# A change to a kernel

A Trainium2 kernel in raw Bass. Each change is traced through the code before it is run; then its result is given, and at the end why.

## The kernel

This version passes the check below. Parts that the changes do not touch are left out, as marked.

~~~python
import concourse.bass as bass
from concourse import mybir
from contextlib import ExitStack
F32 = mybir.dt.float32
BF16 = mybir.dt.bfloat16
I32 = mybir.dt.int32
ALU = mybir.AluOpType
ACT = mybir.ActivationFunctionType
AX = mybir.AxisListType
P = 128
B, T, D = 2, 1024, 256
KT = D // P
NB, NS = 4, 32
GT = 256
NG = T // GT
GN = B * GT
TILES = GN // P
CH = 16
NCH = T // CH
GCH = GT // CH
RING = 2 * CH
ROUND = P
NIB, BETA, KEEP, VNEG, WPREV = range(5)
NCOEF = 5
KROW = 2 * NS + 1
LN_EPS = 1e-5
TINY_GATE = 1e30
# ... lines 28 to 30 left out
HF = P // HD
# ... lines 32 to 39 left out
BLK = 16
# ... lines 41 to 44 left out
class Links:
    def __init__(self, eng, sem, per=0, base=0):
        self.eng, self.sem, self.per, self.base, self.k = eng, sem, per, base, 0
    def __call__(self, ins, passed=None):
# ... lines 49 to 57 left out
class Room:
    def __init__(self, nc, ctx, stage):
        self.nc, self.ctx, self.stage = nc, ctx, stage
        self.sems = []
    def sb(self, name, shape, dt=F32):
        return self.ctx.enter_context(self.nc.sbuf_tensor(f"{self.stage}_{name}", shape, dt))
    def ps(self, name, shape):
        return self.ctx.enter_context(self.nc.psum_tensor(f"{self.stage}_{name}", shape, F32))
    def sem(self, name):
        self.sems.append(self.ctx.enter_context(self.nc.semaphore(f"{self.stage}_{name}")))
        return self.sems[-1]
    def clear_sems(self):
# ... lines 70 to 74 left out
def constants(nc, ident, ones, blockmask, headmask, shift, corner, qmask):
    with ExitStack() as ctx:
        room = Room(nc, ctx, "cst")
        filled, made = room.sem("filled"), room.sem("made")
        ctx.callback(room.clear_sems)
        block = ctx.enter_context(nc.Block())
        @block.gpsimd
        def _(pool):
            pool.memset(ident[:, :], 0.0).then_inc(filled, 1)
            pool.memset(ones[:, :], 1.0).then_inc(filled, 1)
            pool.memset(blockmask[:, :], 1.0).then_inc(filled, 1)
            pool.memset(headmask[:, :, :], 1.0).then_inc(filled, 1)
# ... lines 87 to 100 left out
            pool.affine_select(out=qmask[:, :], in_=qmask[:, :], compare_op=ALU.is_ge, fill=0.0,
                               base=0, pattern=[[-NS, 4]], channel_multiplier=1).then_inc(made, 1)
            pool.wait_ge(made, 6)
            pool.affine_select(out=qmask[:, :], in_=qmask[:, :], compare_op=ALU.is_ge, fill=0.0,
                               base=NS - 1, pattern=[[NS, 4]], channel_multiplier=-1).then_inc(made, 1)
            pool.affine_select(out=blockmask[:, :], in_=blockmask[:, :], compare_op=ALU.is_ge, fill=0.0,
                               base=HD - 1, pattern=[[HD, HF]], channel_multiplier=-1).then_inc(made, 1)
# ... lines 108 to 115 stand in the diff
        sb, sem = room.sb, room.sem
        win, wkr, wq4 = sb("win", [P, KT, D]), sb("wkr", [P, KT, NKR]), sb("wq4", [P, KT, P])
# ... lines 118 to 127 stand in the diff
        cmp, ceq, rank, us = (sb("cmp", [P, TILES, NB, NB]), sb("ceq", [P, TILES, NB, NB]), sb("rank", [P, TILES, NB]),
                                  sb("us", [P, TILES]))
        uw3 = sb("uw3", [P, B, 3, NB])
        wide_w, wide_gate = sb("wide_w", [P, TILES, NB, NS]), sb("wide_gate", [P, TILES, NB, NS])
# ... lines 132 to 138 stand in the diff
        lg_ready, lex_ready, uw_ready, spread = sem("lg_ready"), sem("lex_ready"), sem("uw_ready"), sem("spread")
# ... lines 140 to 146 stand in the diff
        def _(sp):
            for dst, src in ((win, w_inT), (wkr, w_krT), (wq4, w_q4T), (wv, w_vT), (wbeta, w_betaT)):
                sp.dma_start(dst[:, :, :], src.rearrange("(k p) c -> p k c", p=P)).then_inc(loaded, 16)
            sp.dma_start(bbeta[:, :], b_beta).then_inc(loaded, 16)
            def load(g):
# ... lines 152 to 179 stand in the diff
                    for k in range(KT):
# ... lines 181 to 192 stand in the diff
                                       start=(k == 0), stop=(k == KT - 1))
                mm.then_inc(kr_ready, 1)
# ... lines 195 to 204 stand in the diff
                                       start=True, stop=True)
                mm.then_inc(spread, 1)
# ... lines 207 to 232 stand in the diff
            dve.memset(low[:, :, :], 0.0).then_inc(setup, 1)
# ... lines 234 to 243 stand in the diff
                    dve.tensor_copy(kn[:, 2 * h:2 * h + 2, :], pair[:, :, 0:P])
                    ins = dve.tensor_copy(lg[:, 2 * h:2 * h + 2, :], pair[:, :, P:NKR])
                link(ins)
# ... lines 247 to 253 stand in the diff
                link(dve.tensor_reduce(lmx[:, :], lg[:, :, :], AX.X, ALU.max))
                lgn, lgm = bcast(lg[:, :, :], 3, NB), bcast(lg[:, :, :], 2, NB)
                dve.tensor_tensor(cmp[:, :, :, :], lgm, lgn, ALU.is_gt)
                link(dve.tensor_tensor(ceq[:, :, :, :], lgm, lgn, ALU.is_equal))
                link(dve.tensor_tensor(ceq[:, :, :, :], ceq[:, :, :, :], bcast(low[:, :, :], 1, TILES), ALU.mult))
                link(dve.tensor_tensor(cmp[:, :, :, :], cmp[:, :, :, :], ceq[:, :, :, :], ALU.add))
                link(dve.tensor_reduce(rank[:, :, :], cmp[:, :, :, :], AX.X, ALU.add))
                dve.tensor_tensor(lg[:, :, :], lg[:, :, :], bcast(lmx[:, :], 2, NB), ALU.subtract).then_inc(lg_ready, 1)
                dve.wait_ge(ksq_ready, g + 1)
                dve.tensor_reduce(n2[:, :, :], ksq[:, :, :].rearrange("p j (n c) -> p j n c", n=NB), AX.X, ALU.add)\
# ... lines 264 to 271 left out
                link(dve.tensor_reduce(us[:, :].rearrange("p (b h) -> p b h", b=B), cur, AX.X, ALU.add))
                link(dve.tensor_scalar(us[:, :], us[:, :], 1e-8, None, ALU.add))
                link(dve.reciprocal(us[:, :], us[:, :]))
                dve.tensor_tensor(cur, cur, bcast(us[:, :].rearrange("p (b h) -> p b h", b=B), 3, NB), ALU.mult).then_inc(w3_ready, 1)
                dve.wait_ge(w3_ready, g + 1)
                dve.tensor_copy(wide_gate[:, :, :, :], bcast(lex[:, :, :], 3, NS))
                for b in range(B):
                    ins = dve.tensor_copy(wide_w[:, 2 * b:2 * b + 2, :, :], bcast(uw3[:, b, 1:3, :], 3, NS))
                ins.then_inc(uw_ready, 1)
                dve.wait_ge(nrm_ready, g + 1)
# ... lines 282 to 287 stand in the diff
                                  bcast(wprev.rearrange("p (j n) -> p j n", j=TILES), 3, NS), ALU.mult).then_inc(rows_ready, 1)
                dve.tensor_copy(uw3[:, :, 0, :], uw3[:, :, 2, :])
                def steps(kind):
                    return coef[:, :, kind, :, :].rearrange("p c b s -> p b c s")
# ... lines 292 to 300 stand in the diff
                dve.tensor_scalar(steps(KEEP), split(bank[6][:, :]), -1.0, 1.0, ALU.mult, ALU.add)
                link(dve.tensor_copy(wsh[:, :, 1:GT + 1], bank[6][:, :].rearrange("p (b t) -> p b t", b=B)))
                link(dve.tensor_copy(steps(WPREV), wsh[:, :, 0:GT].rearrange("p b (c s) -> p b c s", c=GCH)))
                link(dve.tensor_copy(wsh[:, :, 0], wsh[:, :, GT]))
                dve.tensor_copy(w_last[:, :], wsh[:, :, GT]).then_inc(feat_ready, 1)
# ... lines 306 to 310 left out
class Chain:
    TILES = GT // P
    def __init__(self, room, b, banks):
        self.room, self.b, self.banks = room, b, banks
    def sb(self, name, shape, dt=F32):
        return self.room.sb(f"{name}{self.b}", shape, dt)
    def sem(self, name):
        return self.room.sem(f"{name}{self.b}")
    def y(self, j, bank=3):
# ... lines 320 to 322 left out
    def __call__(self, ins, passed=None):
# ... lines 324 to 331 left out
class Norm:
    LINKS = 3
    def __init__(self, ch, name, src, x, y_ready, half, free=None, bank=3):
        self.ch, self.src, self.x, self.y_ready, self.half, self.free, self.bank = ch, src, x, y_ready, half, free, bank
        self.stats = ch.sb(name + "_stats", [P, CTILES, 6])
        self.mv, self.rstd, self.var = ch.sb(name + "_mv", [P, CTILES, 2]), ch.sb(name + "_rstd", [P, CTILES]), ch.sb(name + "_var", [P, CTILES])
        self.var_ready, self.rstd_ready, self.ready, self.links = (
            ch.sem(name + "_var_ready"), ch.sem(name + "_rstd_ready"), ch.sem(name + "_ready"), ch.sem(name + "_links"))
    def dve(self, dve, g):
        link = ChainLinks(dve, self.links, self.LINKS, g)
# ... lines 342 to 355 left out
        dve.tensor_scalar(self.var[:, :], self.mv[:, :, 1], LN_EPS, None, ALU.add).then_inc(self.var_ready, 1)
# ... lines 357 to 367 left out
class Flip:
    def __init__(self, ch, name, x, x_ready, xT, ident, stride=0):
        self.ch, self.x, self.x_ready, self.xT, self.ident, self.stride = ch, x, x_ready, xT, ident, stride
        self.flipped, self.ready = ch.sem(name + "_flipped"), ch.sem(name + "_ready")
# ... lines 372 to 378 left out
    def act(self, act, g):
        yield
        act.wait_ge(self.flipped, g + 1)
        to = self.xT[:, :, bass.ts(g, GT)] if self.stride else self.xT[:, :, :]
        act.activation(to, self.ch.banks[2][:, :].rearrange("p (k t) -> p k t", k=KT), ACT.Copy).then_inc(self.ready, 1)
class ContextWeights:
    LOADS = 16 * 11
    def __init__(self, room, name, keep_masked, banks, ident, ones, blockmask, headmask):
        self.keep_masked, self.banks = keep_masked, banks
        self.ident, self.ones, self.blockmask, self.headmask = ident, ones, blockmask, headmask
        sb = lambda n, s, dt=F32: room.sb(f"{name}_{n}", s, dt)
        self.w = sb("w", [P, 4, KT, D])
        self.bqk, self.bvo = sb("bqk", [P, 2, KT]), sb("bvo", [1, 2, D])
        self.rough_keys = sb("rough_keys", [P, KT, B, HF, S2], BF16)
        self.keys = sb("keys", [P, KT, B, 2, S2])
        self.vals = sb("vals", [S2, KT, B, QUADS, 2, QUAD])
        self.bias3, self.onesb = sb("bias3", [P, B, S2], BF16), sb("onesb", [P, GT], BF16)
        self.minus = sb("minus", [P, 2 * KT, S2])
    def setup_room(self, room):
        sb, sem = (lambda n, s, dt=F32: room.sb("ctx_" + n, s, dt)), (lambda n: room.sem("ctx_" + n))
        self.ctxT, self.kT, self.v = sb("ctxT", [P, KT, B, S2]), sb("kT", [P, KT, B, S2]), sb("v", [S2, B, D])
        self.mask, self.bias, self.use = sb("mask", [P, B, S2]), sb("bias", [P, B, S2]), sb("use", [P, B, S2])
        self.piece = sb("piece", [P, B, S2], BF16)
        self.nth, self.odd = sb("nth", [P, 2 * KT]), sb("odd", [P, 2])
        self.loaded, self.kv_made, self.k_ready, self.set = sem("loaded"), sem("kv_made"), sem("k_ready"), sem("set")
    def load(self, sp, wq, wk, wv, wo, bq, bk, bv, bo, ctxT, mask):
        for i, w in enumerate((wq, wk, wv, wo)):
            sp.dma_start(self.w[:, i, :, :], w.rearrange("(k p) c -> p k c", p=P)).then_inc(self.loaded, 16)
        for i, b in enumerate((bq, bk)):
            sp.dma_start(self.bqk[:, i, :], b).then_inc(self.loaded, 16)
        for i, b in enumerate((bv, bo)):
            sp.dma_start(self.bvo[:, i, :], b.rearrange("(o c) -> o c", o=1)).then_inc(self.loaded, 16)
        for k in range(KT):
            sp.dma_start(self.ctxT[:, k, :, :], ctxT[k * P:(k + 1) * P, :, :]).then_inc(self.loaded, 16)
        to = self.mask[:, :, :].bitcast(I32) if not self.keep_masked else self.mask[:, :, :]
        sp.dma_start(to, mask.partition_broadcast(P)).then_inc(self.loaded, 16)
    def setup_pe(self, pe):
        pe.wait_ge(self.loaded, self.LOADS)
# ... lines 417 to 434 left out
        link = Links(dve, self.set)
        for ins in self.setup_dve_steps(dve):
            link(ins)
    def setup_dve_steps(self, dve):
        dve.wait_ge(self.loaded, self.LOADS)
# ... lines 440 to 469 left out
class CrossAttention:
    BANK_HEADS = ((0, 6), (6, 12), (12, 16))
    def __init__(self, ch, w):
        self.ch, self.w = ch, w
        sb, sem = (lambda n, s, dt=F32: ch.sb("xa_" + n, s, dt)), (lambda n: ch.sem("xa_" + n))
        self.q, self.qb, self.prob = sb("q", [P, KT, GT]), sb("qb", [P, KT, GT], BF16), sb("prob", [S2, KT, QUADS, 2, GT])
        self.top, self.wide_top, self.topT = sb("top", [P, CTILES, H]), sb("wide_top", [P, CTILES, P]), sb("topT", [P, GT])
        self.rden, self.aT = sb("rden", [P, KT, GT]), sb("aT", [P, KT, GT])
        self.q_made, self.q_ready, self.r_ready, self.r_taken, self.top_ready, self.top_made, self.topT_ready = (
            sem("q_made"), sem("q_ready"), sem("r_ready"), sem("r_taken"), sem("top_ready"), sem("top_made"), sem("topT_ready"))
        self.s_ready, self.p_ready, self.a_made, self.a_ready, self.y_ready, self.links = (
            sem("s_ready"), sem("p_ready"), sem("a_made"), sem("a_ready"), sem("y_ready"), sem("links"))
# ... lines 482 to 546 left out
        for to in (self.qb, self.q):
# ... lines 548 to 561 left out
        link = ChainLinks(dve, self.links, self.LINKS, g)
# ... lines 563 to 582 left out
class EntmaxWeights:
    OT = O1 // P
    LOADS = 16 * 9
    def __init__(self, room, name):
        sb, sem = (lambda n, s: room.sb(f"{name}_{n}", s)), (lambda n: room.sem(f"{name}_{n}"))
        self.proj, self.c = sb("proj", [P, KT, E16]), sb("c", [E16, 2, R])
        self.w1, self.b1, self.o1 = sb("w1", [P, KT, R]), sb("b1", [P, 1]), sb("o1", [P, O1])
        self.w2, self.b2, self.o2 = sb("w2", [P, self.OT, R]), sb("b2", [P, 1]), sb("o2", [P, D])
        self.kk, self.rk, self.runs = sb("kk", [P, E16]), sb("rk", [P, E16]), sb("runs", [P, 2 * B * E16])
        self.loaded, self.set = sem("loaded"), sem("set")
    def load(self, sp, proj, c1, win1, wout1T, c2, win2, wout2T):
        def go(to, src):
            sp.dma_start(to, src).then_inc(self.loaded, 16)
        go(self.proj[:, :, :], proj.rearrange("(k p) c -> p k c", p=P))
        go(self.c[:, 0, :], c1)
        go(self.c[:, 1, :], c2)
        go(self.w1[:, :, :], win1[0:D, :].rearrange("(k p) c -> p k c", p=P))
        go(self.b1[:, :], win1[D:D + 1, :].rearrange("o r -> r o"))
        go(self.o1[:, :], wout1T)
        go(self.w2[:, :, :], win2[0:O1, :].rearrange("(k p) c -> p k c", p=P))
        go(self.b2[:, :], win2[O1:O1 + 1, :].rearrange("o r -> r o"))
        go(self.o2[:, :], wout2T)
    def setup_dve(self, dve):
        link = Links(dve, self.set)
# ... lines 607 to 612 left out
class Beside:
    def __init__(self, *parts):
        self.parts, self.at = list(parts), None
# ... lines 616 to 626 left out
class StepLinks:
    def __init__(self, eng, sem):
        self.eng, self.sem, self.k = eng, sem, 0
# ... lines 630 to 634 left out
class StepNorm:
    def __init__(self, room, name, x, y, y_ready, half):
        self.x, self.y, self.y_ready, self.half = x, y, y_ready, half
        self.stats, self.mv = room.sb(name + "_stats", [P, B, 6]), room.sb(name + "_mv", [P, B, 2])
        self.var, self.rstd, self.low = room.sb(name + "_var", [P, B]), room.sb(name + "_rstd", [P, B]), room.sb(name + "_low", [P, B])
        self.var_ready, self.rstd_ready, self.low_ready, self.ready = (
            room.sem(name + "_var_ready"), room.sem(name + "_rstd_ready"), room.sem(name + "_low_ready"), room.sem(name + "_ready"))
# ... lines 642 to 646 left out
        ins = dve.bn_stats(self.stats[:, 1, :], self.y[1])
# ... lines 648 to 650 left out
        ins = dve.bn_aggr(self.mv[:, 1, :], self.stats[:, 1, :])
# ... lines 652 to 665 left out
class StepLayer:
# ... lines 667 to 669 left out
    def __init__(self, room, banks, acc, context, experts, ident, half, root, wout, xT_all, read_summed):
        self.banks, self.acc, self.w, self.f, self.ident, self.half, self.root, self.wout, self.xT_all, self.read_summed = (
            banks, acc, context, experts, ident, half, root, wout, xT_all, read_summed)
        sb, sem = (lambda n, s, dt=F32: room.sb("st_" + n, s, dt)), (lambda n: room.sem("st_" + n))
        self.xin, self.gate = sb("xin", [P, B, D]), sb("gate", [P, ROUND, B])
# ... lines 675 to 685 left out
        self.x_loaded, self.gate_loaded, self.stored = sem("x_loaded"), sem("gate_loaded"), sem("stored")
# ... lines 687 to 706 left out
    def turn(self, pe, i, norm, bank, at):
# ... lines 708 to 847 left out
    def act(self, act, i):
        w, ff, banks = self.w, self.f, self.banks
        yield self.MIX - 2
        act.wait_ge(self.read_summed, ROUND // CH * (i + 1))
# ... lines 852 to 855 left out
        if i > 0:
            act.wait_ge(self.stored, 16 * i)
# ... lines 858 to 861 left out
        for n, (to, ready) in enumerate(((self.qb, self.qb_ready), (self.q, self.q_ready))):
# ... lines 863 to 908 left out
    def dve(self, dve, i, link):
# ... lines 910 to 915 left out
        ins = dve.scalar_tensor_tensor(self.th[:, :, :], self.th[:, :, :], 1.0, self.sqs[:, :, :], ALU.add, ALU.mult)
# ... lines 917 to 949 left out
        ins = dve.bn_stats(self.estats[:, 1, :], banks[3][:, E16:2 * E16])
# ... lines 951 to 953 left out
        ins = dve.bn_aggr(self.emv[:, 1, :], self.estats[:, 1, :])
        yield from link(ins, at + 2)
        dve.tensor_scalar(self.evar[:, :], self.emv[:, :, 1], 4.0, 4.0 * LN_EPS, ALU.mult, ALU.add).then_inc(self.ss_ready, 1)
# ... lines 957 to 962 left out
        ins = dve.tensor_reduce(self.top1[:, :], z[:, :, :], AX.X, ALU.max)
        yield from link(ins, at + 5.5)
        ins = dve.tensor_tensor(z[:, :, :], z[:, :, :], bcast(self.top1[:, :], 2, E16), ALU.subtract)
# ... lines 966 to 968 left out
        ins = dve.max(zs[:, 0, 1, 0:8], z[:, 1, :])
# ... lines 970 to 972 left out
        ins = dve.match_replace(zr[:, 1, :], zs[:, 0, 1, 0:8], z[:, 1, :], -1e30)
# ... lines 974 to 976 left out
        ins = dve.max(zs[:, 0, 1, 8:16], zr[:, 1, :])
        yield from link(ins, at + 9)
        ins = dve.tensor_tensor(zs[:, 1, :, :], zs[:, 0, :, :], zs[:, 0, :, :], ALU.mult)
        yield from link(ins, at + 9.5)
        ins = dve.tensor_tensor_scan(sums[:, :, :, :].rearrange("p n j e -> p (n j e)"), ff.runs[:, :],
                                     zs[:, :, :, :].rearrange("p n j e -> p (n j e)"), 0.0, ALU.mult, ALU.add)
        yield from link(ins, at + 10)
        ins = dve.tensor_tensor(sums[:, :, :, :].rearrange("p n j e -> p (n j) e"), sums[:, :, :, :].rearrange("p n j e -> p (n j) e"),
                                bcast(ff.rk[:, :], 1, 2 * B), ALU.mult)
        mean, msq, delta = sums[:, 0, :, :], sums[:, 1, :, :], self.delta[:, :, :]
        yield from link(ins, at + 10.5)
        ins = dve.tensor_tensor(delta, mean, mean, ALU.mult)
        yield from link(ins, at + 11)
        ins = dve.tensor_tensor(delta, delta, msq, ALU.subtract)
        yield from link(ins, at + 11.5)
        ins = dve.tensor_tensor(delta, delta, bcast(ff.rk[:, :], 1, B), ALU.add)
# ... lines 993 to 996 left out
        ins = dve.tensor_tensor(tau[:, :, :], mean, tau[:, :, :], ALU.subtract)
        yield from link(ins, at + 17.5)
        ins = dve.tensor_tensor(self.hit[:, :, :], tau[:, :, :], zs[:, 0, :, :], ALU.is_le)
        yield from link(ins, at + 18)
        ins = dve.tensor_reduce(self.st[:, :], self.hit[:, :, :], AX.X, ALU.add)
        yield from link(ins, at + 18.5)
        ins = dve.tensor_tensor(self.hit[:, :, :], bcast(ff.kk[:, :], 1, B), bcast(self.st[:, :], 2, E16), ALU.is_equal)
        yield from link(ins, at + 19)
        ins = dve.tensor_tensor(self.hit[:, :, :], self.hit[:, :, :], tau[:, :, :], ALU.mult)
        yield from link(ins, at + 19.5)
        ins = dve.tensor_reduce(self.st[:, :], self.hit[:, :, :], AX.X, ALU.add)
        yield from link(ins, at + 20)
        ins = dve.tensor_tensor(z[:, :, :], z[:, :, :], bcast(self.st[:, :], 2, E16), ALU.subtract)
        yield from link(ins, at + 20.5)
        ins = dve.tensor_scalar(z[:, :, :], z[:, :, :], 0.0, None, ALU.max)
# ... lines 1012 to 1018 left out
        dve.wait_ge(self.z2_made, i + 1)
# ... lines 1020 to 1026 stand in the diff
    PER = ROUND // CH
# ... lines 1028 to 1035 stand in the diff
        state = sb("state", [P, 2, CH, B, NS])
        flat = sb("flat", [P, FLIPS, P])
        half, root, wout = sb("half", [P, B]), sb("root", [P, B, E16]), sb("wout", [P, D])
        pre = [room.ps(f"pre{b}", [P, 512])[:, 0:NS] for b in range(B)]
# ... lines 1040 to 1046 stand in the diff
        kept = [sem(f"kept{b}") for b in range(B)]
        gap_ready = [sem(f"gap_ready{b}") for b in range(B)]
        state_ready = [sem(f"state_ready{b}") for b in range(B)]
        pre_ready = [sem(f"pre_ready{b}") for b in range(B)]
        context = ContextWeights(room, "xa", False, banks, ident, ones, blockmask, headmask)
        context.setup_room(room)
        experts = EntmaxWeights(room, "ff")
# ... lines 1054 to 1069 stand in the diff
                sp.dma_start(layer.xin[:, :, :], x_in[:, bass.ts(i, ROUND), :].rearrange("b p c -> p b c")).then_inc(layer.x_loaded, 16)
# ... lines 1071 to 1078 stand in the diff
                sp.dma_start(wout[n * NS:(n + 1) * NS, :], w_outT).then_inc(w_loaded, 16)
            sp.dma_start(w_pair[:, :, :], w_qkv[0, :, :].rearrange("(k p) c -> p k c", p=P)).then_inc(pair_loaded, 16)
            load_gate(0)
            load_x(0)
# ... lines 1083 to 1089 stand in the diff
                if at == 3 and i >= 1:
                    sp.wait_ge(layer.mixed, i)
# ... lines 1092 to 1094 left out
            store(NI - 2)
            store(NI - 1)
            sp.wait_ge(layer.stored, 16 * NI)
            sp.wait_ge(pair_loaded, 16)
        @block.vector
        def _(dve):
# ... lines 1101 to 1107 left out
            for b in range(B):
                dve.memset(cand[:, b, :, 2 * NS:KROW], 1.0).then_inc(c_ready[b], 1)
            def coef(kind, h, s, b):
# ... lines 1111 to 1116 left out
            def renew(b, s, weight):
                h, s_ = divmod((s - 1) % RING, CH)
                dve.scalar_tensor_tensor(state[:, h, s_, b, :], cand[:, b, s % 2, 0:NS], weight,
                                         cand[:, b, s % 2, NS:2 * NS], ALU.mult, ALU.add).then_inc(state_ready[b], 1)
            def write(b, s):
# ... lines 1122 to 1124 left out
                dve.scalar_tensor_tensor(pre[b], keys[:, h, b, s_, NS:2 * NS], gap[:, b:b + 1],
                                         state[:, hp, sp_, b, :], ALU.mult, ALU.add).then_inc(pre_ready[b], 1)
# ... lines 1127 to 1154 left out
        def _(act):
            def lay_v(c):
                act.wait_ge(in_loaded[c % 2], PER_LOAD * (c // 2 + 1))
                act.activation(keys[:, c % 2, :, :, 2 * NS], cbuf[:, c % 2, VNEG, :, :], ACT.Copy).then_inc(keys_ready, 1)
# ... lines 1159 to 1169 left out
            for s in range(T):
# ... lines 1171 to 1173 left out
                for b in range(B):
                    act.wait_ge(state_ready[b], s + 1)
                    act.activation(cand[:, b, (s + 1) % 2, NS:2 * NS], state[:, hp, sp_, b, :], ACT.Copy,
                                   scale=cbuf[:, h, KEEP, b, s_:s_ + 1]).then_inc(kept[b], 1)
                    act.wait_ge(pre_ready[b], s + 1)
                    act.activation(cand[:, b, (s + 1) % 2, 0:NS], pre[b], ACT.Tanh,
                                   scale=cbuf[:, h, BETA, b, s_:s_ + 1]).then_inc(c_ready[b], 1)
# ... lines 1181 to 1193 left out
        def _(pe):
            def turn_states(c, part):
                if part == 0:
                    for b in range(B):
                        pe.wait_ge(state_ready[b], (c + 1) * CH + 1)
# ... lines 1199 to 1212 left out
            def set_up():
# ... lines 1214 to 1217 left out
                pe.wait_ge(w_loaded, 16 * NB)
                pe.wait_ge(experts.loaded, experts.LOADS)
# ... lines 1220 to 1231 left out
def self_attention(nc, ident, ones, xT, w, w_qkv, aT_rows):
# ... lines 1233 to 1235 left out
    N = B * PAIRS
# ... lines 1237 to 1241 left out
    with ExitStack() as ctx:
        room = Room(nc, ctx, "self")
        sb, sem = room.sb, room.sem
# ... lines 1245 to 1253 left out
        qk_loaded, v_loaded, setup = sem("qk_loaded"), sem("v_loaded"), sem("setup")
        stored = [sem("stored0"), sem("stored1")]
# ... lines 1256 to 1260 left out
        class Fills:
            def __init__(self, n, first, last):
                self.names = [f for f in FILLS if not (first and f == "DEN0") and not (last and f in AHEAD)]
                self.at = len(AHEAD) if first else n * len(FILLS) + (len(AHEAD) - 1)
# ... lines 1265 to 1270 left out
        class Ahead(Fills):
            def __init__(self):
                self.names, self.at = list(AHEAD), 0
# ... lines 1274 to 1285 left out
        def _(sp):
            def load(h, columns, loaded):
                sp.dma_start(w[:, :, columns], w_qkv[h, :, columns].rearrange("(k p) c -> p k c", p=P) if isinstance(h, int) else
                             w_qkv[bass.ds(h, 1), :, columns].rearrange("o (k p) c -> p (o k) c", p=P)).then_inc(loaded, 16)
            def store(h, n, b, hf):
                wait_apart(sp, (setup, 1), normed, n * 2 + (hf + 1))
                sp.dma_start(aT_rows[bass.ts(h, P), b, hf * HALF:(hf + 1) * HALF], aT[:, hf, :]).then_inc(stored[hf], 16)
# ... lines 1293 to 1313 left out
        def _(pe):
# ... lines 1315 to 1386 left out
            def pair(n, b, first, last):
                fills, other = Fills(n, first, last), 1 - b
                pe.wait_ge(taken, fills.at if first else fills.at - 1)
                for hf in range(2):
# ... lines 1391 to 1393 left out
                    of, to = (b, 1) if hf == 0 else (other, 0)
# ... lines 1395 to 1589 left out
class Fp4Weights:
# ... lines 1591 to 1595 left out
    def __init__(self, room, name, banks, ident):
        self.banks, self.ident = banks, ident
        self.wT = room.sb(name + "_wT", [P, KT, 2 * FI])
        self.wdT = room.sb(name + "_wdT", [P, self.FT, D])
    def setup_room(self, room):
        sem = lambda n: room.sem("ff_" + n)
        self.rows = room.sb("ff_rows", [P, 2, self.FT, D])
        self.rowsd = room.sb("ff_rowsd", [P, KT, FI])
        self.loaded, self.set, self.quantised, self.flipped, self.taken = (
            sem("loaded"), sem("set"), sem("quantised"), sem("flipped"), sem("taken"))
        self.work = QuantiseRoom(room.sb, "ff", self.FT * D)
    def load(self, sp, w_gate, w_up, w_down):
        whole = (self.FT - 1) * P
        for i, w in enumerate((w_gate, w_up)):
            sp.dma_start(self.rows[:, i, 0:self.FT - 1, :], w[0:whole, :].rearrange("(r p) c -> p r c", p=P)).then_inc(self.loaded, 16)
            sp.dma_start(self.rows[0:FI - whole, i, self.FT - 1, :], w[whole:FI, :]).then_inc(self.loaded, 16)
        sp.dma_start(self.rowsd[:, :, :], w_down.rearrange("(k p) c -> p k c", p=P)).then_inc(self.loaded, 16)
    def setup_dve(self, dve):
        link = Links(dve, self.set)
# ... lines 1615 to 1654 left out
class QuantiseRoom:
    def __init__(self, sb, name, n):
        self.n, self.e = sb(name + "_n", [P, n]), sb(name + "_e", [P, n])
        self.amax, self.scale, self.inv = (sb(name + "_" + s, [P, n // BLK]) for s in ("amax", "scale", "inv"))
def quantise(dve, work, to, src):
    N = 1
    for s in src.shape[1:]:
        N *= s
    if len(src.shape) > 2:
        src, to = src.rearrange("p a c -> p (a c)"), to.rearrange("p a c -> p (a c)")
    src, to = src.rearrange("p (n c) -> p n c", c=BLK), to.rearrange("p (n c) -> p n c", c=BLK)
    n, e = (a[:, 0:N].rearrange("p (n c) -> p n c", c=BLK) for a in (work.n, work.e))
    amax, scale, inv = (a[:, 0:N // BLK] for a in (work.amax, work.scale, work.inv))
# ... lines 1668 to 1677 left out
class Fp4FFN:
# ... lines 1679 to 1681 left out
    def __init__(self, ch, w):
        self.ch, self.w = ch, w
        sb, sem = (lambda n, s: ch.sb("ff_" + n, s)), (lambda n: ch.sem("ff_" + n))
        self.xq, self.xqT = sb("xq", [P, CTILES, D]), sb("xqT", [P, KT, GT])
        self.gate, self.h, self.hq, self.hqT = sb("gate", [P, FI]), sb("h", [P, FI]), sb("hq", [P, FI]), sb("hqT", [P, CTILES, self.FT, P])
        self.work = QuantiseRoom(ch.sb, "q", FI)
        self.xq_ready, self.x_flipped, self.xT_ready, self.gu_ready, self.gate_ready, self.h_ready = (
            sem("xq_ready"), sem("x_flipped"), sem("xT_ready"), sem("gu_ready"), sem("gate_ready"), sem("h_ready"))
        self.hq_ready, self.h_flipped, self.hT_ready, self.y_ready, self.links = (
            sem("hq_ready"), sem("h_flipped"), sem("hT_ready"), sem("y_ready"), sem("links"))
# ... lines 1692 to 1730 left out
    def act(self, act, g):
# ... lines 1732 to 1735 left out
        for j in range(CTILES):
# ... lines 1737 to 1739 left out
            act.activation(self.gate[:, self.SPLIT:FI], banks[1][:, 0:self.REST], ACT.Silu).then_inc(self.gate_ready, 1)
# ... lines 1741 to 1750 left out
    def dve(self, dve, g, x, x_ready):
# ... lines 1752 to 1760 left out
        for j in range(CTILES):
            yield
            dve.wait_ge(self.gate_ready, g * CTILES + (j + 1))
            up = self.SPLIT - self.REST
            dve.tensor_tensor(self.h[:, 0:up], self.gate[:, 0:up], banks[1][:, self.REST:self.SPLIT], ALU.mult)
            dve.tensor_tensor(self.h[:, up:FI], self.gate[:, up:FI], banks[2][:, 0:FI - up], ALU.mult).then_inc(self.h_ready, 1)
# ... lines 1767 to 1798 left out
def second_layer(nc, ident, ones, blockmask, headmask, x_rows, aT_rows, w_o, xattn_w, ctxT, mask, ffn_w, out):
    CT = AH * AD // P
    with ExitStack() as ctx:
# ... lines 1802 to 1807 left out
        class Sublayers:
            def __init__(self, b):
# ... lines 1810 to 1812 left out
                self.in_loaded, self.a_loaded, self.y_ready, self.stored = (
                    ch.sem("in_loaded"), ch.sem("a_loaded"), ch.sem("y_ready"), ch.sem("stored"))
# ... lines 1815 to 1836 left out
            def dve(self, dve, g):
                yield
                dve.wait_ge(self.in_loaded, g * 16 + 16)
# ... lines 1840 to 1847 left out
        def _(sp):
            def load(g, c):
                sp.dma_start(c.xin[:, :, :], x_rows[c.ch.b, bass.ts(g, GT), :].rearrange("(j p) c -> p j c", p=P)).then_inc(c.in_loaded, 16)
                sp.dma_start(c.aT[:, :, :], aT_rows[:, c.ch.b, bass.ts(g, GT)].rearrange("(c p) t -> p c t", p=P)).then_inc(c.a_loaded, 16)
# ... lines 1852 to 1854 left out
            def store(g):
                for c in chains:
                    wait_apart(sp, (w_loaded, 16), c.norm3.ready, g + 1)
                    sp.dma_start(out[c.ch.b, bass.ts(g, GT), :].rearrange("(j p) c -> p j c", p=P), c.x[:, :, :]).then_inc(c.stored, 16)
# ... lines 1859 to 1864 left out
            for c in chains:
                sp.wait_ge(c.stored, 16 * (NG + 1))
# ... lines 1867 to 1880 left out
        def _(dve):
# ... lines 1882 to 1884 left out
            for c in chains:
                dve.memset(c.x[:, 0, 0:1], 0.0).then_inc(c.stored, 16)
# ... lines 1887 to 1889 left out
def program(nc, a, outs):
    with ExitStack() as ctx:
        room = Room(nc, ctx, "all")
        ident, ones = room.sb("ident", [P, P]), room.sb("ones", [P, P])
        blockmask, headmask = room.sb("blockmask", [P, HF]), room.sb("headmask", [P, HF, P])
# ... lines 1895 to 1897 left out
        mixer_ctx = ExitStack()
        mixer = Room(nc, mixer_ctx, "mixer")
        w_last = mixer.sb("w_last", [P, B])
        shift, corner, qmask = mixer.sb("shift", [P, P]), mixer.sb("corner", [P, P]), mixer.sb("qmask", [P, 4])
        qbd = mixer.sb("qbd", [P, T * B])
        def scratch(name, *shape):
            return nc.dram_tensor(name, shape, F32, kind="Internal").ap()
# ... lines 1905 to 1914 stand in the diff
        self_attention(nc, ident, ones, xT_all, w_pair, a["w_qkv"], aT_rows)
        keep_ctx.close()
        second_layer(nc, ident, ones, blockmask, headmask, x_rows, aT_rows, a["w_o"],
                     [a["x1_w" + c] for c in "qkvo"] + [a["x1_b" + c] for c in "qkvo"], a["ctxT"], a["mask1"],
                     [a["w_gate"], a["w_up"], a["w_down"]], outs[0])
def layout(v):
    import numpy as np
    wkv = v["L0_attn_W_kv"].reshape(NB, 2, NS, D)
    qkv = v["L1_attn_W_qkv"].reshape(D, PAIRS, 2 * AD, 3)
    one, two = "L0_xattn_", "L1_xattn_"
    lay = {
        "x": v["x"], "xT": np.transpose(v["x"], (2, 0, 1)), "ctxT": np.transpose(v["ctx_1024"], (2, 0, 1)),
# ... lines 1927 to 1959 left out
~~~

## The check

Each version is built for the chip and then run in the instruction-level simulator with its race detector on. The run must end, and the outputs must be finite and agree with the reference within bounds. A version can fail by a data race, a semaphore race, a deadlock, NaN or inf, wrong values, a read of memory that it has not written, or a refusal by the build. The simulator fills memory that was never written with NaN and refuses most reads of bytes that still belong to an earlier tile. The race detector takes semaphore waits and drains, with what follows from them, as order. Queue order serves between TensorE's matmuls and transposes, except in the row-tile case below; on another engine it does not order a compute instruction's write after an earlier compute instruction's read, whatever the distance. It also counts as data races, when nothing orders them, two engines on one PSUM bank and 32-partition quadrant, reads included; two matmuls from different row tiles of one tiling mode into one bank and quadrant; and two Pool instructions in which different Q7 cores both read or both write the same 16 partitions, the cores being counted from each operand's start partition. A wait on an engine's compute instruction covers its earlier compute instructions. Most reads of SBUF or PSUM bytes last written under another tensor's name are refused, padding included.

## Change 1, to the kernel above

~~~diff
--- before.py
+++ after.py
@@ -108,8 +108,23 @@
             pool.affine_select(out=headmask[:, :, :], in_=headmask[:, :, :], compare_op=ALU.is_ge, fill=0.0,
                                base=HD - 1, pattern=[[HD, HF], [-1, P]], channel_multiplier=0).then_inc(made, 1)
             pool.wait_ge(made, 9)
+class StepsIn:
+    STORED = 16 * (1 + B * NB + 1)
+    PER_LOAD = 16 * (NB + 1)
+    def __init__(self, room, k_rows, coef_rows):
+        self.k_rows, self.coef_rows = k_rows, coef_rows
+        self.keys, self.cbuf = room.sb("keys", [P, 2, B, CH, KROW]), room.sb("cbuf", [P, 2, NCOEF, B, CH])
+        self.loaded = [room.sem("in_loaded0"), room.sem("in_loaded1")]
+        self.stored = [room.sem("rows_stored0"), room.sem("rows_stored1")]
+    def load(self, sp, c):
+        h = c % 2
+        for n in range(NB):
+            sp.dma_start(self.keys[n * NS:(n + 1) * NS, h, :, :, :].rearrange("p b s j -> p b (s j)"),
+                         self.k_rows[n, :, bass.ts(c, CH), :].rearrange("b s j -> b (s j)").partition_broadcast(NS))\
+              .then_inc(self.loaded[h], 16)
+        sp.dma_start(self.cbuf[:, h, :, :, :].rearrange("p k b s -> p (k b s)"), self.coef_rows[c, :, :]).then_inc(self.loaded[h], 16)
 def project(nc, ident, shift, corner, qmask, xT, w_inT, w_krT, w_q4T, w_vT, w_betaT, b_beta, k_rows, coef_rows, gate_rows,
-            w_last, qbd):
+            w_last, qbd, steps_in):
     NKR = P + NB
     with ExitStack() as ctx:
         room = Room(nc, ctx, "proj")
@@ -118,10 +133,10 @@
         wv, wbeta, bneg, bbeta = sb("wv", [P, KT, P]), sb("wbeta", [P, KT, P]), sb("bneg", [P, 1]), sb("bbeta", [P, 1])
         xin, xp = sb("xin", [P, KT, B, GT]), sb("xp", [P, KT, GN])
         ebeta, inv = sb("ebeta", [P, GN]), sb("inv", [P, GN])
-        coef = sb("coef", [P, GCH, NCOEF, B, CH])
+        coef2 = sb("coef", [P, 2, GCH, NCOEF, B, CH])
         wsh = sb("wsh", [P, B, GT + 1])
-        gate = sb("gate", [P, GT, B])
-        ksq, kn, krow = sb("ksq", [P, TILES, P]), sb("kn", [P, TILES, P]), sb("krow", [P, TILES, NB, KROW])
+        gate2 = sb("gate", [P, 2, GT, B])
+        ksq, kn, krow2 = sb("ksq", [P, TILES, P]), sb("kn", [P, TILES, P]), sb("krow", [P, 2, TILES, NB, KROW])
         n2, nrm, rk = sb("n2", [P, TILES, NB]), sb("nrm", [P, TILES, NB]), sb("rk", [P, TILES, NB])
         low = sb("low", [P, NB, NB])
         lg, lmx, lex, lsum = sb("lg", [P, TILES, NB]), sb("lmx", [P, TILES]), sb("lex", [P, TILES, NB]), sb("lsum", [P, TILES])
@@ -132,7 +147,7 @@
         bank = [room.ps(f"bank{i}", [P, 512]) for i in range(8)]
         kr = [bank[4 + j // 2][:, (j % 2) * 256:(j % 2) * 256 + NKR] for j in range(TILES)]
         wprev = bank[4][:, 200:200 + TILES * NB]
-        loaded, x_loaded, turn, stored = sem("loaded"), sem("x_loaded"), sem("turn"), sem("stored")
+        loaded, x_loaded, stored = sem("loaded"), sem("x_loaded"), steps_in.stored
         in_ready, xp_ready, v_ready, beta_ready = sem("in_ready"), sem("xp_ready"), sem("v_ready"), sem("beta_ready")
         kr_ready, ebeta_ready, ksq_ready, n2_ready, nrm_ready = (sem("kr_ready"), sem("ebeta_ready"), sem("ksq_ready"),
                                                                  sem("n2_ready"), sem("nrm_ready"))
@@ -140,7 +155,8 @@
         w3_ready, q_ready, q_taken = sem("w3_ready"), sem("q_ready"), sem("q_taken")
         rows_ready, feat_ready, gate_ready, links = sem("rows_ready"), sem("feat_ready"), sem("gate_ready"), sem("links")
         wprev_ready, setup = sem("wprev_ready"), sem("setup")
-        NLOAD, NSTORE, NLINK = 6, 1 + B * NB + 1, 21
+        v_taken, ebeta_taken = sem("v_taken"), sem("ebeta_taken")
+        NLOAD, NLINK = 6, 20
         ctx.callback(room.clear_sems)
         block = ctx.enter_context(nc.Block())
         @block.sync
@@ -152,28 +168,31 @@
                 for k in range(KT):
                     sp.dma_start(xin[:, k, :, :], xT[k * P:(k + 1) * P, :, bass.ts(g, GT)]).then_inc(x_loaded, 16)
             def store(g):
+                done = stored[g % 2]
                 sp.wait_ge(rows_ready, g + 1)
                 for b in range(B):
                     for n in range(NB):
                         sp.dma_start(k_rows[n, b, bass.ts(g, GT), :].rearrange("(j p) c -> p j c", p=P),
-                                     krow[:, 2 * b:2 * b + 2, n, :]).then_inc(stored, 16)
+                                     krow2[:, g % 2, 2 * b:2 * b + 2, n, :]).then_inc(done, 16)
                 sp.wait_ge(gate_ready, g + 1)
-                sp.dma_start(gate_rows[:, bass.ts(g, GT), :], gate[:, :, :]).then_inc(stored, 16)
+                sp.dma_start(gate_rows[:, bass.ts(g, GT), :], gate2[:, g % 2, :, :]).then_inc(done, 16)
                 sp.wait_ge(feat_ready, g + 1)
                 sp.dma_start(coef_rows[bass.ts(g, GCH), :, :].rearrange("c p f -> p c f"),
-                             coef[:, :, :, :, :].rearrange("p c k b s -> p c (k b s)")).then_inc(stored, 16)
-                sp.wait_ge(stored, (g + 1) * (16 * NSTORE))
-                sp.sem_inc(turn, 1)
+                             coef2[:, g % 2, :, :, :, :].rearrange("p c k b s -> p c (k b s)")).then_inc(done, 16)
             load(0)
-            with sp.Fori(0, NG - 1, 1) as g:
-                sp.wait_ge(in_ready, g + 1)
-                load(g + 1)
+            for g in range(NG):
+                if g < NG - 1:
+                    sp.wait_ge(in_ready, g + 1)
+                    load(g + 1)
+                if g == 2:
+                    sp.wait_ge(stored[0], steps_in.STORED)
+                    for c in range(2):
+                        steps_in.load(sp, c)
                 store(g)
-            store(NG - 1)
         @block.tensor
         def _(pe):
             pe.wait_ge(loaded, 16 * NLOAD)
-            with pe.Fori(0, NG, 1) as g:
+            def turn_in(g):
                 pe.wait_ge(x_loaded, (g + 1) * (16 * KT))
                 pe.wait_ge(q_taken, g + 1)
                 for f in range(KT):
@@ -181,12 +200,17 @@
                         mm = pe.matmul(bank[f][:, :], win[:, k, f * P:(f + 1) * P],
                                        xin[:, k, :, :].rearrange("p b t -> p (b t)"), start=(k == 0), stop=(k == KT - 1))
                 mm.then_inc(in_ready, 1)
-                pe.wait_ge(turn, g + 1)
+            turn_in(0)
+            for g in range(NG):
                 pe.wait_ge(xp_ready, (g + 1) * KT)
                 for w, to, ready in ((wbeta, 3, beta_ready), (wv, 2, v_ready)):
+                    if g > 0:
+                        pe.wait_ge(ebeta_ready if to == 3 else v_taken, g)
                     for k in range(KT):
                         mm = pe.matmul(bank[to][:, :], w[:, k, :], xp[:, k, :], start=(k == 0), stop=(k == KT - 1))
                     mm.then_inc(ready, 1)
+                if g > 0:
+                    pe.wait_ge(rows_ready, g)
                 for j in range(TILES):
                     for k in range(KT):
                         mm = pe.matmul(kr[j], xp[:, k, j * P:(j + 1) * P], wkr[:, k, :],
@@ -195,10 +219,15 @@
                 for k in range(KT):
                     mm = pe.matmul(bank[0][:, :], wq4[:, k, :], xp[:, k, :], start=(k == 0), stop=(k == KT - 1))
                 mm.then_inc(q_ready, 1)
+                if g < NG - 1:
+                    turn_in(g + 1)
                 pe.wait_ge(w3_ready, g + 1)
                 pe.matmul(wprev, shift[:, :], uw3[:, :, 1:3, :], start=True, stop=False)
                 pe.matmul(wprev, corner[:, :], uw3[:, :, 0:2, :], start=False, stop=True).then_inc(wprev_ready, 1)
                 pe.wait_ge(uw_ready, g + 1)
+                if g > 0:
+                    pe.wait_ge(feat_ready, g)
+                    pe.wait_ge(gate_ready, g)
                 for src, to in ((wide_w, 6), (wide_gate, 7)):
                     for j in range(TILES):
                         mm = pe.matmul(bank[to][:, j * P:(j + 1) * P], src[:, j, :, :].rearrange("p n c -> p (n c)"), ident[:, :],
@@ -207,26 +236,34 @@
         @block.scalar
         def _(act):
             act.wait_ge(setup, 1)
-            with act.Fori(0, NG, 1) as g:
+            def take_in(g):
                 for f in range(KT):
                     if f == 0:
                         act.wait_ge(in_ready, g + 1)
                     act.activation(xp[:, f, :], bank[f][:, :], ACT.Silu).then_inc(xp_ready, 1)
+            take_in(0)
+            for g in range(NG):
                 act.wait_ge(beta_ready, g + 1)
+                if g > 0:
+                    act.wait_ge(ebeta_taken, g)
                 act.activation(ebeta[:, :], bank[3][:, :], ACT.Exp, bias=bneg[:, :], scale=-1.0).then_inc(ebeta_ready, 1)
                 act.wait_ge(lg_ready, g + 1)
                 act.activation(ksq[:, :, :], kn[:, :, :], ACT.Square).then_inc(ksq_ready, 1)
                 act.activation(lex[:, :, :], lg[:, :, :], ACT.Exp).then_inc(lex_ready, 1)
                 act.wait_ge(n2_ready, g + 1)
                 act.activation(nrm[:, :, :], n2[:, :, :], ACT.Sqrt).then_inc(nrm_ready, 1)
+                if g < NG - 1:
+                    take_in(g + 1)
                 act.wait_ge(spread, g + 1)
-                act.activation(gate[:, :, :].rearrange("p t b -> p b t"),
+                if g >= 2:
+                    act.wait_ge(stored[g % 2], steps_in.STORED)
+                act.activation(gate2[:, g % 2, :, :].rearrange("p t b -> p b t"),
                                bank[7][:, :].rearrange("p (b t) -> p b t", b=B), ACT.Copy).then_inc(gate_ready, 1)
         @block.vector
         def _(dve):
             dve.wait_ge(loaded, 16 * NLOAD)
             dve.memset(wsh[:, :, 0:1], 0.0)
-            dve.memset(krow[:, :, :, 2 * NS:KROW], 0.0)
+            dve.memset(krow2[:, :, :, :, 2 * NS:KROW], 0.0)
             dve.memset(uw3[:, :, :, :], 0.0).then_inc(q_taken, 1)
             dve.tensor_scalar(bneg[:, :], bbeta[:, :], -1.0, None, ALU.mult).then_inc(setup, 1)
             dve.wait_ge(setup, 1)
@@ -234,10 +271,11 @@
             dve.wait_ge(setup, 2)
             for n in range(1, NB):
                 ins = dve.memset(low[:, n, 0:n], 1.0)
-            ins.then_inc(turn, 1)
-            with dve.Fori(0, NG, 1) as g:
+            ins.then_inc(setup, 1)
+            dve.wait_ge(setup, 3)
+            for g in range(NG):
                 link = Links(dve, links, NLINK, g)
-                dve.wait_ge(turn, g + 1)
+                krow, coef = krow2[:, g % 2, :, :, :], coef2[:, g % 2, :, :, :, :]
                 dve.wait_ge(kr_ready, g + 1)
                 for h in range(2):
                     pair = bank[4 + h][:, :].rearrange("p (j c) -> p j c", j=2)
@@ -247,7 +285,7 @@
                 dve.wait_ge(q_ready, g + 1)
                 for b in range(B):
                     ins = dve.tensor_tensor(
-                        qbd[:, bass.ds(g * GN, GN)].rearrange("p (t s b) -> p t s b", s=2, b=B)[:, :, :, b],
+                        qbd[:, g * GN:(g + 1) * GN].rearrange("p (t s b) -> p t s b", s=2, b=B)[:, :, :, b],
                         bank[0][:, b * GT:(b + 1) * GT].rearrange("p (t s) -> p t s", s=2),
                         bcast(qmask[:, :].rearrange("p (s b) -> p s b", b=B)[:, :, b], 1, GT // 2), ALU.mult)
                 ins.then_inc(q_taken, 1)
@@ -282,6 +320,8 @@
                 link(dve.tensor_scalar(nrm[:, :, :], nrm[:, :, :], 1e-6, None, ALU.add))
                 link(dve.reciprocal(rk[:, :, :], nrm[:, :, :]))
                 heads = kn[:, :, :].rearrange("p j (n c) -> p j n c", n=NB)
+                if g >= 2:
+                    dve.wait_ge(stored[g % 2], steps_in.STORED)
                 link(dve.tensor_tensor(krow[:, :, :, NS:2 * NS], heads, bcast(rk[:, :, :], 3, NS), ALU.mult))
                 dve.wait_ge(wprev_ready, g + 1)
                 dve.tensor_tensor(krow[:, :, :, 0:NS], krow[:, :, :, NS:2 * NS],
@@ -292,9 +332,10 @@
                 def split(ap):
                     return ap.rearrange("p (b c s) -> p b c s", b=B, c=GCH)
                 dve.wait_ge(v_ready, g + 1)
-                dve.tensor_scalar(steps(VNEG), split(bank[2][:, :]), -1.0, None, ALU.mult)
+                dve.tensor_scalar(steps(VNEG), split(bank[2][:, :]), -1.0, None, ALU.mult).then_inc(v_taken, 1)
                 dve.wait_ge(ebeta_ready, g + 1)
-                link(dve.tensor_scalar(inv[:, :], ebeta[:, :], TINY_GATE, 1.0, ALU.min, ALU.add))
+                dve.tensor_scalar(inv[:, :], ebeta[:, :], TINY_GATE, 1.0, ALU.min, ALU.add).then_inc(ebeta_taken, 1)
+                dve.wait_ge(ebeta_taken, g + 1)
                 dve.tensor_scalar(steps(NIB), split(inv[:, :]), -1.0, None, ALU.mult)
                 link(dve.reciprocal(steps(BETA), split(inv[:, :])))
                 dve.wait_ge(spread, g + 1)
@@ -1020,7 +1061,7 @@
         dve.wait_ge(self.g_ready, i + 1)
         dve.scalar_tensor_tensor(self.zT[:, 1, :], banks[0][:, 0:2 * P], ff.b2[:, :], self.g[:, :], ALU.add, ALU.mult).then_inc(self.z1_ready, 1)
         yield from self.norm3.dve(dve, i, link, self.READ3)
-def mix_layer(nc, ident, ones, blockmask, headmask, k_rows, coef_rows, gate_rows, qbd, w_last, x_in, w_outT, xattn_w, ctxT, mask, ffn_w,
+def mix_layer(nc, ident, ones, blockmask, headmask, steps_in, gate_rows, qbd, w_last, x_in, w_outT, xattn_w, ctxT, mask, ffn_w,
               x_rows, xT_all, w_qkv, w_pair):
     FLIPS = CH * B * NS // P
     NI = T // ROUND
@@ -1028,8 +1069,7 @@
     with ExitStack() as ctx:
         room = Room(nc, ctx, "mix")
         sb, sem = room.sb, room.sem
-        keys = sb("keys", [P, 2, B, CH, KROW])
-        cbuf = sb("cbuf", [P, 2, NCOEF, B, CH])
+        keys, cbuf, in_loaded = steps_in.keys, steps_in.cbuf, steps_in.loaded
         cand = sb("cand", [P, B, 2, KROW])
         prod = sb("prod", [P, B, KROW])
         gap = sb("gap", [P, B])
@@ -1040,7 +1080,6 @@
         out = room.ps("out", [P, 512])
         flip, acc = out[:, 0:2 * P], out[:, 2 * P:2 * P + ROUND * B]
         banks = [room.ps(f"bank{i}", [P, 512]) for i in range(5)]
-        in_loaded = [sem("in_loaded0"), sem("in_loaded1")]
         keys_ready, flipped, flat_ready, read_summed = sem("keys_ready"), sem("flipped"), sem("flat_ready"), sem("read_summed")
         zeroed, w_loaded, pair_loaded = sem("zeroed"), sem("w_loaded"), sem("pair_loaded")
         c_ready = [sem(f"c_ready{b}") for b in range(B)]
@@ -1054,16 +1093,9 @@
         layer = StepLayer(room, banks, acc, context, experts, ident, half, root, wout, xT_all, read_summed)
         ctx.callback(room.clear_sems)
         block = ctx.enter_context(nc.Block())
-        PER_LOAD = 16 * (NB + 1)
+        PER_LOAD = steps_in.PER_LOAD
         @block.sync
         def _(sp):
-            def load(c):
-                h = c % 2
-                for n in range(NB):
-                    sp.dma_start(keys[n * NS:(n + 1) * NS, h, :, :, :].rearrange("p b s j -> p b (s j)"),
-                                 k_rows[n, :, bass.ts(c, CH), :].rearrange("b s j -> b (s j)").partition_broadcast(NS))\
-                      .then_inc(in_loaded[h], 16)
-                sp.dma_start(cbuf[:, h, :, :, :].rearrange("p k b s -> p (k b s)"), coef_rows[c, :, :]).then_inc(in_loaded[h], 16)
             def load_gate(i):
                 sp.dma_start(layer.gate[:, :, :], gate_rows[:, bass.ts(i, ROUND), :]).then_inc(layer.gate_loaded, 16)
             def load_x(i):
@@ -1071,8 +1103,8 @@
             def store(i):
                 sp.wait_ge(layer.norm3.ready, i + 1)
                 sp.dma_start(x_rows[:, bass.ts(i, ROUND), :].rearrange("b p c -> p b c"), layer.x[:, :, :]).then_inc(layer.stored, 16)
-            for c in range(2):
-                load(c)
+            for n in range(2):
+                sp.wait_ge(steps_in.stored[n], steps_in.STORED * NG // 2)
             context.load(sp, *xattn_w, ctxT, mask)
             experts.load(sp, *ffn_w)
             for n in range(NB):
@@ -1083,7 +1115,7 @@
             for c in range(NCH - 2):
                 for b in range(B):
                     sp.wait_ge(c_ready[b], (c + 1) * CH + 1)
-                load(c + 2)
+                steps_in.load(sp, c + 2)
                 i, at = c // PER, c % PER
                 if at == 0 and i >= 2:
                     store(i - 2)
@@ -1905,10 +1937,12 @@
         k_rows = scratch("k_rows", NB, B, T, KROW)
         coef_rows, gate_rows = scratch("coef_rows", NCH, P, NCOEF * B * CH), scratch("gate_rows", P, T, B)
         x_rows, aT_rows = scratch("x_rows", B, T, D), scratch("aT_rows", AH * AD, B, T)
+        steps_in = StepsIn(mixer, k_rows, coef_rows)
+        mixer_ctx.callback(mixer.clear_sems)
         constants(nc, ident, ones, blockmask, headmask, shift, corner, qmask)
         project(nc, ident, shift, corner, qmask, a["xT"], a["w_inT"], a["w_krT"], a["w_q4T"], a["w_vT"], a["w_betaT"], a["b_beta"],
-                k_rows, coef_rows, gate_rows, w_last, qbd)
-        mix_layer(nc, ident, ones, blockmask, headmask, k_rows, coef_rows, gate_rows, qbd, w_last, a["x"], a["w_outT"],
+                k_rows, coef_rows, gate_rows, w_last, qbd, steps_in)
+        mix_layer(nc, ident, ones, blockmask, headmask, steps_in, gate_rows, qbd, w_last, a["x"], a["w_outT"],
                   [a["x0_w" + c] for c in "qkvo"] + [a["x0_b" + c] for c in "qkvo"], a["ctxT"], a["mask0"],
                   [a["ff_" + n] for n in ("proj", "C1", "Win1", "Wout1", "C2", "Win2", "Wout2")], x_rows, xT_all, a["w_qkv"], w_pair)
         mixer_ctx.close()
~~~

### Trace

1. The diff in order.
 - `StepsIn` is new: `keys`, `cbuf`, `loaded[0..1]` and `stored[0..1]`, with `STORED = 160` and `PER_LOAD = 80`.
 - `project`: `coef2`, `gate2` and `krow2` get two slots, `turn` goes, `NLINK` goes from 21 to 20, and `v_taken` and `ebeta_taken` are added.
 - SP: unrolled; `store` no longer waits for its DMAs; at `g == 2` chunks 0 and 1 are loaded.
 - PE: `turn_in(g + 1)` moves ahead, with waits before banks 2, 3, 4/5 and 6/7.
 - ACT: `take_in(g + 1)` moves ahead, with a wait on `stored` before `gate2`.
 - DVE: `setup` goes to 3, slot views are used, and there is a wait on `stored` before `krow`.
 - `mix_layer`: takes `keys`, `cbuf` and the semaphores from `steps_in`; SP first waits for both `stored` at `STORED * NG // 2`.
 - `program`: builds `steps_in` in `mixer` and registers `mixer.clear_sems`.

2. Counts. With NG=4, TILES=4, B=2 and NB=4, each group has 8 k_rows stores, one gate and one coef: 10 × 16 = 160 = `STORED`. Groups 0 and 2 use `stored[0]`, 1 and 3 use `stored[1]`; both end at 320 = 160·4//2. Each `StepsIn.load` adds 5 × 16 = 80. The counts agree.

3. Can group 2's increments meet a wait of 160 on `stored[0]`? SP itself waits for 160 before `store(2)`. For `stored[1]`, `store(3)` needs `rows_ready` 4, and DVE raises that only after its own wait for `stored[1]` at 160. ACT's wait is thus satisfied by group 1 alone. The full 160 means every DMA of that group has landed.

4. PE and bank 0. `turn_in(0)` needs `q_taken` 1, from the memset of `uw3`. In trip 0 q goes to bank 0 after `xp_ready` 2, so Silu has read banks 0 and 1. `turn_in(1)` waits for `q_taken` 2, DVE's read of q. At trip 3 no further `turn_in` is issued. Bank 0 closes by `pe.wait_ge(q_taken, g + 1)`.

5. Other banks. Bank 3 in trip 1 waits for `ebeta_ready` 1, bank 2 for `v_taken` 1. Banks 4 and 5 wait for `rows_ready` 1, raised by the instruction that reads `wprev`, the last reader of bank 4. Banks 6 and 7 wait for `feat_ready` and `gate_ready`. Within bank 4 the `kr` groups and `wprev` follow one another, so a start flag clears no open group.

6. SBUF reuse. `xp`: `take_in(g+1)` waits for `in_ready` g+2, after the PE matmuls that read `xp`. `xin`: the load follows `in_ready`. `ebeta`: `ebeta_taken`. `lex`, `ksq`: ACT waits for the next `lg_ready`, a later DVE instruction than their readers. `wide_*`: DVE waits for `spread` each trip. `inv` is written, then `dve.wait_ge(ebeta_taken, g + 1)` precedes its readers; one link was replaced, so 20 is right.

7. Could the look-ahead deadlock? In trip 1 PE needs `x_loaded` for group 2, which SP issues after `store(0)`. That store needs group 0's `rows_ready`, `gate_ready` and `feat_ready`, all obtainable after PE's spread of group 0. SP at `g == 2` waits for stores it has already issued. DVE and ACT at g=2 wait for the same. No cycle.

8. Early step loads. Chunks 0 and 1 are steps 0..31, inside group 0's rows, read after `stored[0]` is 160. Later loads come after both reach 320. `keys` and `cbuf` live in `mixer` and keep their names. `mixer.clear_sems` was registered after the mixer tensors and semaphores entered `mixer_ctx`, so it runs before they are released.

9. End of `project`. The old `store` ended with `sp.wait_ge(stored, (g + 1) * (16 * NSTORE))`; this is gone. Nothing in `project` waits for groups 2 and 3 to finish: the last waits on `stored` are for 160. At exit those DMAs may still read `krow2`, `coef2` and `gate2`, whose space goes to `mix_layer`. The Trainium skill's DMA page says that only the full completion increment shows that a DMA is done; for these stores of SP a barrier among engines does not give that. The code elsewhere waits for such DMAs by hand, as in `sp.wait_ge(pair_loaded, 16)`.

10. Which bytes do these sources hold? Counted from the common base, in bytes per partition: win to bbeta 6184, xin and xp to 14376, ebeta and inv to 18472. `coef2` is 18472 to 38952, `wsh` to 41008, `gate2` to 45104, ksq and kn to 49200, `krow2` 49200 to 57520 (padding ignored).

11. What does `mix_layer` place there? cand 1040, prod 520, gap 8, state 8192, flat 4096, then half, root and wout, about 15.0 KB in all. The printed early DVE writes, `dve.memset(cand...)` and the `state` writes, therefore fall on old `win`/`xin`/`xp` bytes, whose reads are finished. From there `context.w` runs to about 23.2 KB, and the context and expert tensors continue across `coef2`, `gate2` and `krow2`.

12. Are the writes of those tensors ordered? All SP loads come after `sp.wait_ge(steps_in.stored[n], ...)`. Context setup on PE and DVE starts with `wait_ge(self.loaded, self.LOADS)`, which follows that wait. These close.

13. `EntmaxWeights.setup_dve` is different. It begins with `link = Links(dve, self.set)`, with no wait on `loaded` printed; `kk`, `rk` and `runs` have no load, so DVE computes them. Sizes rest on S2 and O1, which are left out. With heads split 6, 6, 4 over banks, S2 near 80, and R=128, O1=256, context ends near 46.0 KB and `kk` near 51.3 KB: inside slot 0 of `krow2`, which `store(2)` reads. The exact place is an estimate, but `krow2` spans over 8 KB around it.

14. Is that setup before any wait tied to `stored`? Its call site is left out. DVE gained no wait on `stored` in `mix_layer`, and `setup_dve_steps`, a generator, suggests that context setup is spread between steps rather than blocking at the start. The first 30 steps need only `in_loaded`, already filled from `project`, so DVE can run ahead of SP's new wait. A constant-building write before a `loaded` wait would race with the DMA read of `krow2`.

15. Weighing. Inside `project` every reuse closes on a named wait. The fault that remains is the removed completion wait at its end: only SP is held in `mix_layer`, while DVE and the others may write over store sources. Whether an early write hits them turns on hidden lines and sizes, so it is likely rather than certain. The forecast is a data race between the last groups' row stores and a setup write of `mix_layer`; otherwise the version passes.

Verdict before the run: it fails with a data race (chance of passing: 45 in 100).

### Result

The version failed with a data race.

~~~text
RaceCondition: Single-core race (core 0)
WRITE(mix_ff_kk) without proper synchronization with prior op READ(proj_krow) that updates mixer_rows_stored1 to 272, but this WRITE only waited on mixer_rows_stored1 >= 160. The prior op is SDMA packets on HWDGE queue of SP (qSPDynamicHW) engines 0,1,2,3,4,5,6,7,8,9,10,11,12,13,14,15 (#60 on engine 0).
Prior Instruction I-178 :  SP DMACopy out=[dt.float32@k_rows_set+382720:[[65, 128], [8320, 2], [1, 65]]] in=[dt.float32@proj_krow_set+1690:[[2080, 128], [260, 2], [1, 65]]] queue=qSPDynamicHW mode=Copy oob_is_err=True cce_op=AluOpType.bypass single_packet=False ant_dge_precooked=True  update:S[mixer_rows_stored1]+=16
Current Instruction I-1236 : DVE Memset out=[dt.float32@mix_ff_kk_set:[[16, 128], [1, 1]]] mode=Const constant=1065353216 
~~~

## Trying a fix

Step 9 found it, with steps 13 and 15: mix_ff_kk lands on proj_krow. The prior op is group 3's seventh row store (b=1, n=2): 160 + 7·16 = 272 on mixer_rows_stored1, while the DVE Memset knows only 160. SP must wait for both final counts before project ends.

~~~diff
--- before.py
+++ after.py
@@ -190,4 +190,6 @@
                         steps_in.load(sp, c)
                 store(g)
+            for n in range(2):
+                sp.wait_ge(stored[n], steps_in.STORED * NG // 2)
         @block.tensor
         def _(pe):
~~~

Each semaphore ends at 160·4//2 = 320, so all store reads end before SP leaves the block, and mix_layer's writes on any engine follow, as with the old wait. The slots, look-ahead and early loads stay. No space or count changes; SP's later wait is merely repeated. The remaining risk is a later race that the first one hid, perhaps around keys or the clearing of the mixer semaphores. Chance of passing: 86 in 100.

The patched version passed the check.

The pass confirms that waiting for both final counts closes the race and that no later one was hidden; the patched version was not run on a chip. The patch cures the fault but adds more order than needed: `mix_layer` starts only after the last stores, an overlap given up. Thus "SP must wait" before `project` ends is too strong: a wait before the overlapping writers would do. No other printed place needs mending.

## Why change 1 failed

The Trainium skill's DMA page gives the deciding rule: only the full completion increment shows that a transfer has landed, so a write by another engine over its source is ordered when it stands behind a wait for that count. Before the change, `sp.wait_ge(stored, (g + 1) * (16 * NSTORE))` stood at the end of `store`, just before `sp.sem_inc(turn, 1)`, so `project` could not end, and its SBUF could not pass on, with a store in flight. On a chip an overwritten source could reach `k_rows` and be read back (not run).

The trace in hindsight. The forecast was right. Step 9 decided it, and step 13 picked the right writer, an `EntmaxWeights` tensor that no DMA loads.

Its place was wrong: "inside slot 0 of `krow2`, which `store(2)` reads". The reported pair is slot 1 and `store(3)`: the offset 1690 is past the slot size of 1040 elements. The step had marked the place as an estimate, resting on guessed S2 and O1.

Step 14 rested on left-out call sites; the message settles its doubt, since DVE reached the memset with 160 only. The byte sums of steps 10 and 11 recount correctly, though by them `state` ends at 9760, before `xp` begins at 10280, so step 11 names `xp` wrongly; nothing turns on it. Step 12 closes the loads but not this memset, as step 13 says. Steps 3 to 8 found no open reuse inside `project`, and the patched version's pass bears that out.

To carry over. When a change drops the wait for a stage's last DMA stores, check whether the next stage's tensors can take the sources' SBUF and whether every write there, from any engine, is ordered behind a wait for the full completion count, be it the writer's own wait or another engine's that it follows.
